# A change to a kernel

A Trainium2 kernel in raw Bass. Each change is traced through the code before it is run; then its result is given, and at the end why.

## The inputs

From the reference program:

~~~python
kernel_name = 'mk_adaln_d1_jaxref_r8_6d157e'
~~~

The reference program's inputs, by name, type and shape:

~~~text
L0_attn_x: float32 [2, 1024, 128]
L0_attn_Wk: float32 [128, 128]
L0_attn_Wq: float32 [128, 128]
L0_attn_Wv: float32 [128, 128]
L0_attn_Wo: float32 [128, 128]
L0_attn_bo: float32 [128]
L0_attn_kln_w: float32 [8]
L0_attn_kln_b: float32 [8]
L0_attn_qln_w: float32 [8]
L0_attn_qln_b: float32 [8]
L0_ffn_router_w: float32 [128, 8]
L0_ffn_w1: float32 [8, 128, 512]
L0_ffn_b1: float32 [8, 512]
L0_ffn_w2: float32 [8, 512, 128]
L0_ffn_b2: float32 [8, 128]
L0_c: float32 [2, 128]
L0_wmod: float32 [128, 768]
~~~

## The kernel

This version passes the check below. Parts that the changes do not touch are left out, as marked.

~~~python
from contextlib import ExitStack
import concourse.bass as bass
from concourse import mybir
F32 = mybir.dt.float32
BF16 = mybir.dt.bfloat16
I32 = mybir.dt.int32
U32 = mybir.dt.uint32
ALU = mybir.AluOpType
ACT = mybir.ActivationFunctionType
AX = mybir.AxisListType
P = 128
EPS = 1e-5
NEG = -1e30
FAR = 1e6
Q_PART = [0, 0, 1, 0, 2, 1]
K_PART = [0, 1, 0, 2, 0, 1]
TERMS = len(Q_PART)
SAFE = 64.0
BF16_ONES = 1.0 + 0x3F80 / 2.0 ** 23
def adaln_block(nc, x, Wk, Wq, Wv, Wo, bo, kln_w, kln_b, qln_w, qln_b,
                router_w, w1, b1, w2, b2, c, wmod, out):
    B, T, D = x.shape
    HD = kln_w.shape[0]
    H = D // HD
    E = router_w.shape[1]
    F = w1.shape[2]
    FC = F // P
    NT = T // P
    TT = B * NT
    CAP = B * T // E
    NS = E * CAP
    SPE = CAP // P
    NP = H // 2
    SCALE = 1.0 / float(HD) ** 0.5
    XW = D + 4
    assert D == P and HD == 8 and E == 8 and NT == 8 and T * 4 == 8 * 512
    KM = 2 * TERMS * HD
    ON_POOL = (Q_PART.count(2) + K_PART.count(2))
    STACK_DMAS = [2 * TERMS - ON_POOL, 2 * TERMS]
    ALL_QUERIES = [[(0, 0, 4)], [(0, 4, 4)], [(1, 1, 3), (3, 3, 1)], [(1, 4, 4)],
                   [(2, 2, 2), (6, 6, 2)], [(2, 4, 4)], [(3, 4, 4)], [(4, 4, 4)], [(5, 5, 3), (7, 7, 1)]]
    FIRST_HALF = [[(0, 0, 4)], [(1, 1, 3), (3, 3, 1)], [(2, 2, 2)]]
    SECOND_HALF = [[(0, 4, 4)], [(1, 4, 4)], [(2, 4, 4)], [(3, 4, 4)], [(4, 4, 4)], [(5, 5, 3), (7, 7, 1)],
                   [(6, 6, 2)]]
    ROUNDS = ([(0, p, ALL_QUERIES, 0, NT) for p in range(NP)]
              + [(1, p, FIRST_HALF, 0, NT // 2) for p in range(NP)]
              + [(1, p, SECOND_HALF, NT // 2, NT // 2) for p in range(NP)])
    NR = len(ROUNDS)
    NU = [len(r[2]) for r in ROUNDS]
    FIRST = [sum(NU[:r]) for r in range(NR + 1)]
    WHERE = [(r, u) for r in range(NR) for u in range(NU[r])]
    TOTAL = len(WHERE)
    TOKEN_UNIT = {9: 4, 3: 1, 7: 5}
    def masked(n):
        r, u = WHERE[n]
        return any(j == i0 for j, i0, _ in ROUNDS[r][2][u])
    def width(n):
        r, u = WHERE[n]
        return sum(count for _, _, count in ROUNDS[r][2][u]) * P
    STAGES = TT // 4
    STEPS = ["turn", "project", "modulate", "turn_h", "logits", "counts"]
    ORDER = [(0, "turn"), (1, "turn"), (0, "project"), (0, "modulate"), (0, "turn_h"), (0, "logits"),
             (0, "counts"), (1, "project"), (1, "modulate"), (1, "turn_h"), (1, "logits"), (1, "counts"),
             (2, "turn"), (2, "project"), (2, "modulate"), (2, "turn_h"), (2, "logits"), (2, "counts")]
    ORDER += [(3, step) for step in STEPS]
    ON_PE = [step for step in ORDER if step[1] != "modulate"]
    SIDE = {(0, 2): ("parts", 0), (0, 6): ("parts", 1), (1, 2): ("parts", 2), (1, 6): ("parts", 3),
            (2, 2): ("rows", 0), (3, 2): ("bias", 0), (3, 6): ("bias", 1)}
    for item, at in zip(ORDER, ((9, 0), (15, 0), (15, 2), (16, 0), (16, 6), (17, 1), (17, 3), (18, 0), (18, 1),
                                (19, 1), (19, 3), (19, 6), (20, 2), (20, 4), (21, 0), (21, 6), (22, 1), (22, 4))):
        SIDE[at] = item
    assert B == 2 and NT == 8 and STAGES == 4 and len(set(SIDE)) == len(SIDE)
    ROUTER_EXP = {(17, 5): 0, (20, 0): 1, (22, 5): 2}
    SCATTERS = {18: 3, 19: 1, 20: 3, 21: 1, 22: 2, 23: 2}
    UNITS = [(half, e) for half in range(SPE) for e in range(E)]
    GROUP = E // 2
    NY = 4
    assert SPE == 2
    xs_dram = nc.dram_tensor("dispatched", [NS, XW], F32, kind="Internal").ap()
    xl_dram = nc.dram_tensor("dispatched_last", [NS, XW], F32, kind="Internal").ap()
    out_rows = out.rearrange("b t d -> (b t) d")
    with ExitStack() as ctx:
        def sb(name, shape, dt=F32):
            return ctx.enter_context(nc.sbuf_tensor(name, shape, dt))
        def ps(name, shape):
            return ctx.enter_context(nc.psum_tensor(name, shape, F32))
        def sem(name):
            return ctx.enter_context(nc.semaphore(name))
        psS = [ps("psS0", [P, 2, 512]), ps("psS1", [P, 2, 512])]
        psO = [ps("psO0", [P, 512]), ps("psO1", [P, 512])]
        psN = ps("psN", [P, 512])
        psM = ps("psM", [P, 512])
        ident = sb("ident", [P, P])
        onesb = sb("onesb", [P, P], BF16)
        upper = sb("upper", [P, P], BF16)
        e8 = sb("e8", [HD, P])
        mask = sb("mask", [P, T])
        desc8 = sb("desc8", [P, NT, E])
        tokid = sb("tokid", [P, TT])
        zeros = sb("zeros", [P, XW * SPE])
        epsc = sb("epsc", [P, 1])
        warm = sb("warm", [P, 1])
        xt = sb("xt", [P, TT, D])
        wst = sb("wst", [P, 2, D])
        wmean = sb("wmean", [P, 2 * H])
        wcen = sb("wcen", [P, 2, D])
        wqk = sb("wqk", [P, 2, D])
        wv = sb("wv", [P, D])
        wo = sb("wo", [P, D])
        bob = sb("bob", [P, D])
        lnr = sb("lnr", [4, HD])
        lnb = sb("lnb", [1, 4, HD])
        crow = sb("crow", [B, D])
        wm = sb("wm", [P, 6 * D])
        rw = sb("rw", [P, E])
        b1r = sb("b1r", [E, F])
        ownr = sb("ownr", [1, 2, P])
        own = sb("own", [P, 2])
# ... lines 119 to 125 left out
        modc = sb("modc", [P, 2, B])
        modr = sb("modr", [P, B, 4, D])
        gsign = sb("gsign", [P, B, 2, D])
        wog = sb("wog", [P, B, D])
# ... lines 130 to 133 left out
        bst = sb("bst", [P, NT, 6])
        mv = sb("mv", [P, NT, 2])
        nw = sb("nw", [P, 4, NT])
        xn = sb("xn", [P, NT, D])
        hT = sb("hT", [P, T])
# ... lines 139 to 154 left out
        NPB = 4
# ... lines 156 to 159 left out
        attnT = sb("attnT", [P, T])
        h2 = sb("h2", [P, NT, XW])
        h2T = attnT
        rt = sb("rt", [P, 4, NT, E])
        ro = sb("ro", [P, 8, NT])
        oh = sb("oh", [P, STAGES, 4, E], BF16)
        ohs32 = sb("ohs32", [P, 3, E])
        ohsum = sb("ohsum", [P, 3, E], BF16)
# ... lines 168 to 170 left out
        w2s = w12[:, E * F:2 * E * F].rearrange("p (e f) -> p e f", e=E)
        xe = sb("xe", [P, SPE, E, XW])
        xl = stack[1][:, :, :, :].rearrange("p a h t -> p (a h t)").bitcast(F32)[:, 0:SPE * E * XW].rearrange(
            "p (s e w) -> p s e w", s=SPE, e=E)
        back = sb("back", [P, SPE, E], U32)
# ... lines 176 to 201 left out
        g_ch = sem("g_ch")
        n_mv = sem("n_mv")
        n_std = sem("n_std")
        n_f = sem("n_f")
        n_a = sem("n_a")
# ... lines 207 to 252 left out
        t_pe = sem("t_pe")
        t_v = sem("t_v")
        t_s = sem("t_s")
        t_l = sem("t_l")
        t_e = sem("t_e")
        z_d = sem("z_d")
        d_d = [sem(f"d_d{r}") for r in range(STAGES)]
        x_d = [sem(f"x_d{i}") for i in range(2 * SPE)]
        x_l = [sem(f"x_l{i}") for i in range(2 * SPE)]
# ... lines 262 to 275 left out
        K_POOL = 5
        block = ctx.enter_context(nc.Block())
        def read_flag(engine, word, name):
            register = engine.alloc_register(name)
            engine.reg_load(register, word[0:1, 0:1])
            return engine.snap(register)
        def stack_part(engine, b, part, placed, sides=(0, 1)):
            for a in sides:
                order = (Q_PART, K_PART)[a]
                for n in range(TERMS):
                    if order[n] == part:
                        engine.dma_start(stack[b][2 * HD * n:2 * HD * (n + 1), a, :, :],
                                         parts[:, a, part, :]).then_inc(placed, 16)
        @block.sync
        def _(sp):
            sp.dma_start(crow[:, :], c).then_inc(l_small, 16)
            sp.dma_start(xt[:, 0:NT, :], x[0].rearrange("(t p) d -> p t d", p=P)).then_inc(l_x[0], 16)
            for n, v in enumerate((qln_w, qln_b, kln_w, kln_b)):
                sp.dma_start(lnr[n:n + 1, :], v.rearrange("(a s) -> a s", a=1)).then_inc(l_small, 16)
# ... lines 295 to 301 left out
            for b in range(1, B):
                sp.dma_start(xt[:, b * NT:(b + 1) * NT, :],
                             x[b].rearrange("(t p) d -> p t d", p=P)).then_inc(l_x[b], 16)
            sp.dma_start(wo[:, :], Wo).then_inc(l_late, 16)
            sp.dma_start(bob[:, :], bo.partition_broadcast(P)).then_inc(l_late, 16)
            sp.dma_start(rw[:, :], router_w).then_inc(l_late, 16)
            def stack_shift(b):
                sp.wait_ge(m_p, 3 * (b + 1))
                for n in range(3):
                    at = KM + 2 * n
                    sp.dma_start(stack[b][at:at + 2, 0, :, :], mparts[:, n, :]).then_inc(m_d[b], 16)
            sp.wait_ge(k_st[0], 1)
            sp.wait_ge(q_r, 3)
# ... lines 315 to 340 left out
            def write_result(r):
                sp.wait_ge(t_v, ORDER.index((r, "project")) + 1)
                b, t0 = divmod(4 * r, NT)
                sp.dma_start(out[b].rearrange("(t p) d -> p t d", p=P)[:, t0:t0 + 4, :],
                             xt[:, 4 * r:4 * r + 4, :]).then_inc(f_o, 16)
            def read_rows(rows, into, half, done):
                for g in range(2):
                    experts = slice(GROUP * g, GROUP * (g + 1))
                    sp.dma_start(into[:, half, experts, :], rows.rearrange(
                        "(e s p) w -> p s e w", s=SPE, p=P)[:, half, experts, :]).then_inc(done[2 * half + g], 16)
            for r in range(STAGES - 1):
                write_result(r)
            for r in range(STAGES - 1):
                sp.wait_ge(d_d[r], 16 * 4)
            for half in range(SPE):
                read_rows(xs_dram, xe, half, x_d)
# ... lines 357 to 359 left out
            wait_for_last = read_flag(sp, late, "late")
            write_result(STAGES - 1)
            with sp.If(wait_for_last != 0):
                sp.wait_ge(d_d[STAGES - 1], 16 * 4)
                read_rows(xl_dram, xl, 0, x_l)
            sp.wait_ge(d_d[STAGES - 1], 16 * 4)
            read_rows(xl_dram, xl, 1, x_l)
            for i in range(NY):
                sp.wait_ge(y_d[i], 16 * len(UNITS) // NY)
        @block.gpsimd
        def _(pool):
            chain = [0]
            def link(ins):
                chain[0] += 1
                ins.then_inc(g_ch, 1)
                pool.wait_ge(g_ch, chain[0])
            def fill_stack(b):
                for a, value in enumerate((0.0, BF16_ONES)):
                    ins = nc.gpsimd.memset(stack[b][:, a, :, :].rearrange("p h t -> p (h t)").bitcast(F32), value)
                ins.then_inc(k_st[b], 1)
# ... lines 380 to 403 left out
            nc.gpsimd.iota(desc8[:, :, :], pattern=[[0, NT], [-1, E]], base=E, channel_multiplier=0,
                           allow_small_or_imprecise_dtypes=True).then_inc(v_set, 1)
            nc.gpsimd.iota(tokid[:, :], pattern=[[P, TT]], base=0, channel_multiplier=1,
                           allow_small_or_imprecise_dtypes=True).then_inc(v_set, 1)
            def third_parts():
                for n in range(4):
                    half, a = divmod(n, 2)
                    pool.wait_ge(q_2, n + 1)
                    nc.gpsimd.tensor_tensor(parts[:, a, 2, 512 * half:512 * half + 512], res[:, n % 2, :],
                                            parts[:, a, 1, 512 * half:512 * half + 512],
                                            ALU.subtract).then_inc(q_3, 1)
            def scatter(t):
                stage = t // 4
                if t % 4 == 0:
                    pool.wait_ge(t_v, ORDER.index((stage, "counts")) + 1)
                nc.gpsimd.indirect_dma_start(
                    out=(xl_dram if stage == STAGES - 1 else xs_dram)[:, :],
                    out_offset=bass.IndirectOffsetOnAxis(ap=slot[:, t:t + 1], axis=0),
                    in_=h2[:, t % NT, :], in_offset=None, bounds_check=NS - 1,
                    oob_is_err=False).then_inc(d_d[stage], 16)
            def mask_units():
                sent = 0
                for n in range(TOTAL):
                    r, u = WHERE[n]
                    if masked(n):
                        pool.wait_ge(s_exp, n + 1)
                        at = 0
                        for j, i0, count in ROUNDS[r][2][u]:
                            if j == i0:
                                v = pbuf[n % NPB][:, :, at:at + P]
                                ins = nc.gpsimd.affine_select(
                                    out=v, in_=v, compare_op=ALU.is_ge, fill=0.0, base=0,
                                    pattern=[[0, 2], [1, P]], channel_multiplier=-1)
                            at += count * P
                        ins.then_inc(s_mask, 1)
                    if u == NU[r] - 1 and r in SCATTERS:
# ... lines 440 to 449 left out
            for t in range(mask_units(), TT):
                scatter(t)
            pool.wait_ge(f_o, 16 * STAGES)
            for n, (half, e) in enumerate(UNITS):
                pool.wait_ge(x_i, n // GROUP + 1)
# ... lines 455 to 461 left out
        def _(act):
            act.wait_ge(c_cp, 1)
            nc.scalar.activation(silu[:, 0, :], cT[:, :], ACT.Exp, scale=-1.0).then_inc(c_exp, 1)
            def token_std(count, tiles):
                act.wait_ge(n_mv, count)
                nc.scalar.activation(nw[:, 0, tiles], mv[:, tiles, 1], ACT.Sqrt, bias=epsc[:, :]).then_inc(n_std, 1)
            act.wait_ge(c_ep, 1)
            nc.scalar.activation(warm[:, :], epsc[:, :], ACT.Sqrt).then_inc(a_ch, 1)
            def normalise(b, half):
                act.wait_ge(n_f, b + 1)
                for t in range(4 * half, 4 * half + 4):
                    ins = nc.scalar.activation(xn[:, t, :], xt[:, b * NT + t, :], ACT.Identity,
                                               bias=nw[:, 1, t:t + 1], scale=nw[:, 3, t:t + 1])
                ins.then_inc(n_a, 1)
            token_std(1, slice(0, NT))
            normalise(0, 1)
            act.wait_ge(c_modc, 1)
            def router_exp(stage):
                act.wait_ge(t_l, stage + 1)
                tiles = slice(4 * (stage % 2), 4 * (stage % 2) + 4)
                nc.scalar.activation(rt[:, 1, tiles, :], rt[:, 0, tiles, :], ACT.Exp).then_inc(t_e, 1)
            def modulate(b, half, src):
                act.wait_ge(n_T, 2 * b + half + 1)
                if b:
                    act.wait_ge(q_mm, 4)
                    act.wait_ge(v_mm, 2)
                nc.scalar.activation(hT[:, 512 * half:512 * half + 512], src[:, :], ACT.Identity,
                                     bias=modc[:, 0, b:b + 1], scale=modc[:, 1, b:b + 1]).then_inc(n_h, 1)
# ... lines 490 to 505 left out
            def copy_v(b, src):
                for n in range(2):
                    act.wait_ge(v_mm, 2 * b + n + 1)
                    t0 = b * NT + 4 * n
                    nc.scalar.activation(v9[:, t0:t0 + 4, :, 0:HD],
                                         src[n][:, :].rearrange("p (t h s) -> p t h s", t=4, h=H),
                                         ACT.Copy).then_inc(v_cp, 1)
            def second(n):
                half, a = divmod(n, 2)
                act.wait_ge(q_r, n + 1)
                nc.scalar.activation(parts[:, a, 1, 512 * half:512 * half + 512], res[:, n % 2, :],
                                     ACT.Copy).then_inc(q_2, 1)
            for half in range(2):
                modulate(0, half, (psN, psM)[half])
            token_std(2, slice(0, NT))
            squares(0)
            copy_v(0, psO)
# ... lines 523 to 545 left out
            for n in range(TOTAL):
                w = width(n)
                if n < B:
                    act.wait_ge(c_mr, n + 1)
                    nc.scalar.activation(modr[:, n, :, :].rearrange("p a d -> p (a d)"), psO[n][:, :],
                                         ACT.Copy).then_inc(c_mc, 1)
                act.wait_ge(s_mm, n + 1)
                if n >= NPB:
                    act.wait_ge(s_pv, n - NPB + 1)
                nc.scalar.activation(pbuf[n % NPB][:, :, 0:w], psS[n % 2][:, :, 0:w], ACT.Exp).then_inc(s_exp, 1)
                if WHERE[n] in ROUTER_EXP:
                    router_exp(ROUTER_EXP[WHERE[n]])
            act.wait_ge(a_ch, 2)
            nc.scalar.activation(warm[:, :], epsc[:, :], ACT.Sqrt).then_inc(a_ch, 1)
            token_std(3, slice(4, NT))
            act.wait_ge(a_ch, 3)
            nc.scalar.activation(warm[:, :], epsc[:, :], ACT.Exp).then_inc(a_ch, 1)
            router_exp(STAGES - 1)
            for n, (half, e) in enumerate(UNITS):
                act.wait_ge(x_i, n // GROUP + 1)
                if n >= NY:
                    act.wait_ge(y_cp, n - NY + 1)
                nc.scalar.activation(yw[:, n % NY, :], modr[:, 0, 3, :], ACT.Copy,
                                     scale=xe[:, half, e, D + 1:D + 2]).then_inc(w_a, 1)
                act.wait_ge(h_mm, 2 * n + 1)
# ... lines 571 to 577 left out
        def _(dve):
            chain = [0]
            V = nc.vector
            def link(ins):
                chain[0] += 1
                ins.then_inc(v_ch, 1)
                dve.wait_ge(v_ch, chain[0])
            def rsqrt(v, scale, a, y, t, r):
                link(V.tensor_scalar(a, v, scale, EPS, ALU.mult, ALU.add))
                link(V.tensor_scalar(t.bitcast(I32), a.bitcast(I32), 1, None, ALU.arith_shift_right))
                link(V.tensor_scalar(y.bitcast(I32), t.bitcast(I32), -1.0, float(0x5f3759df), ALU.mult, ALU.add))
                for i in range(3):
                    link(V.tensor_tensor(t, y, y, ALU.mult))
                    link(V.scalar_tensor_tensor(out=t, in0=a, scalar=-0.5, in1=t, op0=ALU.mult, op1=ALU.mult))
                    link(V.scalar_tensor_tensor(out=(r if i == 2 else y), in0=t, scalar=1.5, in1=y,
                                                op0=ALU.add, op1=ALU.mult))
            def tile_stats(src, tiles):
                for t in tiles:
                    ins = V.bn_stats(bst[:, t, :], src(t))
                link(ins)
            def tile_moments(tiles):
                for t in tiles:
                    ins = V.bn_aggr(mv[:, t, :], bst[:, t, :])
                return ins
            def tile_rstd(tiles, count):
                tile_moments(tiles).then_inc(n_mv, 1)
                dve.wait_ge(n_std, count)
                link(V.reciprocal(nw[:, 3, tiles.start:tiles.stop], nw[:, 0, tiles.start:tiles.stop]))
            def tile_rsqrt(t0, t1):
                link(tile_moments(range(t0, t1)))
                rsqrt(mv[:, t0:t1, 1], 1.0, *(nw[:, i, t0:t1] for i in range(4)))
            def offsets():
                V.scalar_tensor_tensor(out=nw[:, 1, :], in0=mv[:, :, 0], scalar=-1.0, in1=nw[:, 3, :],
                                       op0=ALU.mult, op1=ALU.mult).then_inc(n_f, 1)
            V.memset(epsc[:, :], EPS).then_inc(c_ep, 1)
# ... lines 613 to 618 left out
            dve.wait_ge(l_x[0], 16)
            tile_stats(lambda t: xt[:, t, :], range(NT))
            dve.wait_ge(c_exp, 1)
            link(V.tensor_scalar(silu[:, 1, :], silu[:, 0, :], 1.0, None, ALU.add))
            link(V.reciprocal(silu[:, 2, :], silu[:, 1, :]))
            V.tensor_tensor(sT[:, :], cT[:, :], silu[:, 2, :], ALU.mult).then_inc(c_silu, 1)
            tile_rstd(range(NT), 1)
            offsets()
            for t in range(4):
                ins = V.tensor_scalar(xn[:, t, :], xt[:, t, :], mv[:, t, 0:1], nw[:, 3, t:t + 1],
                                      ALU.subtract, ALU.mult)
            ins.then_inc(n_xn, 1)
            dve.wait_ge(c_mod, 1)
            V.tensor_copy(modc[:, 0, :], psM[:, 64:64 + B])
            V.tensor_scalar(modc[:, 1, :], psM[:, 64 + B:64 + 2 * B], 1.0, None, ALU.add)
            V.tensor_scalar(lncol[:, 0:2], psM[:, 72:74], SCALE, None, ALU.mult)
            V.tensor_copy(lncol[:, 2:4], psM[:, 74:76]).then_inc(c_modc, 1)
            V.tensor_copy(own[:, :], psM[:, 76:78]).then_inc(c_own, 1)
# ... lines 637 to 649 left out
            dve.wait_ge(n_a, 1)
            tile_stats(lambda t: xt[:, NT + t, :], range(NT))
            tile_moments(range(NT)).then_inc(n_mv, 1)
            dve.wait_ge(n_std, 2)
            link(V.reciprocal(nw[:, 3, :], nw[:, 0, :]))
            offsets()
            def sums(b):
                for n in range(4):
                    dve.wait_ge(q_sq, 4 * b + n + 1)
                    V.tensor_reduce(var[:, n, :].rearrange("p (c h) -> p c h", h=NP),
                                    sq[:, n % 2, :].rearrange("p (c s h) -> p c h s", s=HD, h=NP),
                                    AX.X, ALU.add).then_inc(q_var, 1)
            def rstds(b, half):
                dve.wait_ge(q_std, 2 * b + half + 1)
                cols = slice(128 * half, 128 * half + 128)
                link(V.reciprocal(rstd[:, cols], std[:, cols]))
            def scaled(n, src):
                V.tensor_tensor(
                    qkn[:, 2 * n:2 * n + 2, :, :].rearrange("p t a (g s h) -> p (t a g) s h", g=2, s=HD),
                    src.rearrange("p (c s h) -> p c s h", s=HD, h=NP),
                    rstd[:, 64 * n:64 * n + 64].rearrange("p (c o h) -> p c o h", o=1, h=NP).to_broadcast(
                        [P, 8, HD, NP]), ALU.mult).then_inc(q_n, 1)
# ... lines 672 to 676 left out
            for n in range(4):
# ... lines 678 to 681 left out
                if n >= 2:
                    dve.wait_ge(q_3, n - 1)
                V.tensor_tensor(res[:, n % 2, :], qkf[:, n % 2, :], first, ALU.subtract).then_inc(q_r, 1)
            dve.wait_ge(l_late, 16 * 7)
            w_, b_ = lnb[:, 0:4:2, :], lnb[:, 1:4:2, :]
# ... lines 687 to 697 left out
            link(V.scalar_tensor_tensor(out=bsum[:, 1:2], in0=bsum[:, 1:2], scalar=-1.0, in1=bsum[:, 1:2],
                                        op0=ALU.mult, op1=ALU.max))
            link(V.tensor_scalar(bsum[:, 1:2], bsum[:, 1:2], SCALE, None, ALU.mult))
            link(V.scalar_tensor_tensor(out=bsum[:, 0:1], in0=bsum[:, 0:1], scalar=1.0 / SCALE, in1=bsum[:, 1:2],
                                        op0=ALU.mult, op1=ALU.add))
# ... lines 703 to 705 left out
            link(V.tensor_scalar(bsum[:, 6:7], bsum[:, 7:8], SAFE, -1.0, ALU.is_le, ALU.mult))
            V.tensor_scalar(flag[:, :], bsum[:, 6:7], 1.0, None, ALU.add).then_inc(c_fl, 1)
            dve.wait_ge(c_silu, 1)
            for b in range(B):
                ins = V.tensor_copy(silub[:, b, :], sT[:, b:b + 1].to_broadcast([P, P]))
            ins.then_inc(c_sb, 1)
            def split(n):
# ... lines 713 to 723 left out
                link(V.tensor_copy(first, qkf[:, n % 2, :]))
                link(V.tensor_tensor(res[:, n % 2, :], qkf[:, n % 2, :], first, ALU.subtract))
                link(V.tensor_copy(second, res[:, n % 2, :]))
                V.tensor_tensor(third, res[:, n % 2, :], second, ALU.subtract).then_inc(b_3, 1)
            def mod_rows():
                dve.wait_ge(c_mc, B)
                for b in range(B):
                    V.tensor_scalar(modr[:, b, 2, :], modr[:, b, 2, :], 1.0, None, ALU.add)
                    for i, a in enumerate((0, 3)):
                        ins = V.tensor_scalar(gsign[:, b, i, :], modr[:, b, a, :], 0.0, 2.0, ALU.is_ge, ALU.mult)
                link(ins)
                for b in range(B):
                    for a in (0, 3):
                        ins = V.scalar_tensor_tensor(out=modr[:, b, a, :], in0=modr[:, b, a, :], scalar=-1.0,
                                                     in1=modr[:, b, a, :], op0=ALU.mult, op1=ALU.max)
                link(ins)
                for b in range(B):
                    for a in (0, 3):
                        ins = V.tensor_scalar(modr[:, b, a, :], modr[:, b, a, :], 0.25, None, ALU.max)
                link(ins)
                for b in range(B):
                    for i, a in enumerate((0, 3)):
                        ins = V.scalar_tensor_tensor(out=modr[:, b, a, :], in0=gsign[:, b, i, :], scalar=-1.0,
                                                     in1=modr[:, b, a, :], op0=ALU.add, op1=ALU.mult)
                link(ins)
                for b in range(B):
                    V.tensor_tensor(wog[:, b, :], wo[:, :], modr[:, b, 0, :], ALU.mult)
                    ins = V.tensor_tensor(bog[:, b, :], bob[:, :], modr[:, b, 0, :], ALU.mult)
                ins.then_inc(c_modc, 1)
            def add_bias(b):
                dve.wait_ge(c_modc, 2)
                xs = xt[:, b * NT:(b + 1) * NT, :]
                link(V.tensor_tensor(xs, xs, bog[:, b:b + 1, :].to_broadcast([P, NT, D]), ALU.add))
            def own_rows(b, p, buffer, cols):
                for g in range(2):
                    ins = V.tensor_scalar(qz[:, buffer, g, cols], stack[b][:, 0, p, cols], own[:, g:g + 1], None,
                                          ALU.mult)
                return ins
            def lay_q(r):
                b, p, _, t0, count = ROUNDS[r]
                if p == 0 and t0 == 0:
                    dve.wait_ge(st_d[b], 16 * STACK_DMAS[b])
                    dve.wait_ge(st_g, 16 * ON_POOL)
                if r >= 2:
                    dve.wait_ge(s_mm, FIRST[r - 1])
                own_rows(b, p, r % 2, slice(t0 * P, (t0 + count) * P)).then_inc(q_z, 1)
            def lay_first():
                dve.wait_ge(c_own, 1)
                dve.wait_ge(st_d[0], 16 * STACK_DMAS[0])
                dve.wait_ge(st_g, 16 * ON_POOL)
                own_rows(0, 0, 0, slice(0, T // 2)).then_inc(q_z0, 1)
            m_chain = [0]
            def m_link(ins):
                m_chain[0] += 1
                ins.then_inc(m_ch, 1)
                dve.wait_ge(m_ch, m_chain[0])
            def lay_pair(b, p):
                if p == 0:
                    dve.wait_ge(st_d[b], 16 * STACK_DMAS[b])
                    dve.wait_ge(st_g, 16 * ON_POOL)
                own_rows(b, p, p % 2, slice(0, T)).then_inc(m_z, 1)
            def maxima(b):
                dve.wait_ge(v_set, 4)
# ... lines 787 to 803 left out
                                               in0=psS[m % 2][:, :, :].rearrange("p a c -> p (a c)")[:, 0:w],
                                               in1=mask[:, T - w:T], scale=1.0, scalar=-3e38,
                                               op0=ALU.add, op1=ALU.max,
                                               accum_out=mx[:, i, g * NP + p:g * NP + p + 1]).then_inc(m_rd, 1)
                for half in range(2):
                    dve.wait_ge(m_T, 2 * b + half + 1)
                    if b == 0:
                        dve.wait_ge(q_r, 4)
                        dve.wait_ge(q_2, 4)
                        dve.wait_ge(q_3, 4)
                    else:
                        dve.wait_ge(b_3, 4)
                    V.tensor_scalar(negm[:, 512 * half:512 * half + 512],
                                    (psN, psM)[half][0:H, :], -1.0, None, ALU.mult).then_inc(m_cp, 1)
                dve.wait_ge(m_cp, 2 * b + 2)
                dve.wait_ge(st_d[b], 16 * STACK_DMAS[b])
                dve.wait_ge(st_g, 16 * ON_POOL)
                V.tensor_copy(mparts[:, 0, :], negm[:, :]).then_inc(m_p, 1)
                dve.wait_ge(m_p, 3 * b + 1)
                m_link(V.tensor_tensor(mres[:, :], negm[:, :], mparts[:, 0, :], ALU.subtract))
                V.tensor_copy(mparts[:, 1, :], mres[:, :]).then_inc(m_p, 1)
                dve.wait_ge(m_p, 3 * b + 2)
                V.tensor_tensor(mparts[:, 2, :], mres[:, :], mparts[:, 1, :], ALU.subtract).then_inc(m_p, 1)
                dve.wait_ge(m_d[b], 16 * 3)
            def copy_sums(r):
                t0, count = ROUNDS[r][3:]
                cols = slice(t0 // 2 * P, (t0 + count) // 2 * P)
                dve.wait_ge(s_pv, FIRST[r + 1])
                if r >= 2:
                    dve.wait_ge(o_mm, r - 1)
                V.tensor_copy(ots[:, r % 2, cols], psO[r % 2][:, cols]).then_inc(o_cp, 1)
            def divide(r):
                b, p, _, t0, count = ROUNDS[r]
                dve.wait_ge(o_mm, r + 1)
                if r == NP:
                    dve.wait_ge(t_pe, 1)
                if r == 2 * NP:
                    dve.wait_ge(t_pe, 2)
                tiles = slice(t0, t0 + count)
                v = psN[:, :].rearrange("p (t g r) -> p t g r", t=NT, g=2)[:, tiles]
                link(V.reciprocal(rl[:, r % 2, tiles, :], v[:, :, :, HD]))
                V.tensor_tensor(attn[:, tiles, 2 * HD * p:2 * HD * (p + 1)].rearrange("p t (g s) -> p t g s", g=2),
                                v[:, :, :, 0:HD],
                                rl[:, r % 2, tiles, :].rearrange("p t (g o) -> p t g o", o=1).to_broadcast(
                                    [P, count, 2, HD]), ALU.mult).then_inc(o_n, 1)
            def router(stage, step):
                index = ORDER.index((stage, step))
                b = stage // 2
                h0 = 4 * (stage % 2)
                t0 = 4 * stage
                tiles = slice(h0, h0 + 4)
                if step != "modulate":
                    dve.wait_ge(t_pe, ON_PE.index((stage, step)) + 1)
                if step in ("turn", "turn_h"):
                    V.tensor_copy(attnT[:, P * h0:P * h0 + 512], psM[:, :]).then_inc(t_v, 1)
                if step == "project":
                    xs = xt[:, t0:t0 + 4, :].rearrange("p t d -> p (t d)")
                    V.tensor_tensor(xs, xs, psM[:, :], ALU.add).then_inc(t_v, 1)
                    dve.wait_ge(t_v, index + 1)
                    tile_stats(lambda t: xt[:, t0 + t - h0, :], range(h0, h0 + 4))
                    if stage == STAGES - 1:
                        tile_rstd(range(h0, h0 + 4), 3)
                    else:
                        tile_rsqrt(h0, h0 + 4)
                if step == "modulate":
                    if stage >= 2:
                        dve.wait_ge(d_d[stage - 2], 16 * 4)
                    for t in range(4):
                        ins = V.scalar_tensor_tensor(out=h2[:, h0 + t, 0:D], in0=xt[:, t0 + t, :],
                                                     scalar=mv[:, h0 + t, 0:1], in1=modr[:, b, 2, :],
                                                     op0=ALU.subtract, op1=ALU.mult)
                    link(ins)
                    for t in range(h0, h0 + 4):
                        V.scalar_tensor_tensor(out=h2[:, t, 0:D], in0=h2[:, t, 0:D], scalar=nw[:, 3, t:t + 1],
                                               in1=modr[:, b, 1, :], op0=ALU.mult, op1=ALU.add)
                    link(V.memset(h2[:, tiles, D:XW], 0.0))
                    V.tensor_scalar(h2[:, tiles, D], tokid[:, t0:t0 + 4], 1.0, None, ALU.add).then_inc(t_v, 1)
                if step == "logits":
                    lg = psM[:, 0:4 * E].rearrange("p (t e) -> p t e", e=E)
                    link(V.tensor_reduce(ro[:, 0, tiles], lg, AX.X, ALU.max))
                    V.tensor_tensor(rt[:, 0, tiles, :], lg,
                                    ro[:, 0, tiles].rearrange("p (t o) -> p t o", o=1).to_broadcast([P, 4, E]),
                                    ALU.subtract).then_inc(t_l, 1)
                    dve.wait_ge(t_l, stage + 1)
                    link(V.scalar_tensor_tensor(out=rt[:, 2, tiles, :], in0=rt[:, 0, tiles, :], scalar=0.0,
                                                in1=desc8[:, tiles, :], op0=ALU.is_ge, op1=ALU.mult))
                    link(V.tensor_reduce(ro[:, 1, tiles], rt[:, 2, tiles, :], AX.X, ALU.max))
                    V.tensor_tensor(oh[:, stage, :, :], desc8[:, tiles, :],
                                    ro[:, 1, tiles].rearrange("p (t o) -> p t o", o=1).to_broadcast([P, 4, E]),
                                    ALU.is_equal).then_inc(t_v, 1)
                    if stage + 1 < STAGES:
                        dve.wait_ge(t_v, index + 1)
                        link(V.tensor_reduce(ohs32[:, stage, :], oh[:, stage, :, :].rearrange("p t e -> p e t"),
                                             AX.X, ALU.add))
                        if stage:
                            link(V.tensor_tensor(ohs32[:, stage, :], ohs32[:, stage, :], ohs32[:, stage - 1, :],
                                                 ALU.add))
                        V.tensor_copy(ohsum[:, stage, :], ohs32[:, stage, :]).then_inc(t_s, 1)
                if step == "counts" and stage == STAGES - 2:
                    link(V.tensor_scalar(few[:, 0, :], psM[0:1, 128:128 + E], -1.0, None, ALU.mult))
                    link(V.tensor_reduce(few[:, 1, 0:1], few[:, 0, :], AX.X, ALU.max))
                    link(V.tensor_scalar(few[:, 1, 1:2], few[:, 1, 0:1], -float(P), -1.0, ALU.is_le, ALU.mult))
                    V.tensor_scalar(late[:, :], few[:, 1, 1:2], 1.0, None, ALU.add).then_inc(c_f2, 1)
                if step == "counts":
                    dve.wait_ge(t_e, stage + 1)
                    cnt = psM[:, 64:64 + 4 * E].rearrange("p (t e) -> p t e", e=E)
                    link(V.tensor_reduce(ro[:, 2, tiles], rt[:, 1, tiles, :], AX.X, ALU.add))
                    V.reciprocal(ro[:, 3, tiles], ro[:, 2, tiles])
                    link(V.tensor_tensor(rt[:, 3, tiles, :], cnt, oh[:, stage, :, :], ALU.mult))
                    link(V.tensor_reduce(ro[:, 4, tiles], rt[:, 3, tiles, :], AX.X, ALU.add))
                    link(V.tensor_scalar(ro[:, 5, tiles], ro[:, 4, tiles], float(CAP), None, ALU.is_le))
                    V.tensor_copy(h2[:, tiles, D + 1 + b], ro[:, 3, tiles])
                    link(V.scalar_tensor_tensor(out=ro[:, 6, tiles], in0=ro[:, 1, tiles], scalar=-float(CAP),
                                                in1=ro[:, 4, tiles], op0=ALU.mult, op1=ALU.add))
                    link(V.scalar_tensor_tensor(out=ro[:, 7, tiles], in0=ro[:, 5, tiles], scalar=-FAR,
                                                in1=ro[:, 6, tiles], op0=ALU.mult, op1=ALU.add))
                    V.tensor_scalar(slot[:, t0:t0 + 4], ro[:, 7, tiles], FAR + E * CAP - 1, None,
                                    ALU.add).then_inc(t_v, 1)
            def add_last(group):
                half, g = divmod(group, 2)
                experts = slice(GROUP * g, GROUP * (g + 1))
                dve.wait_ge(x_l[group], 16)
                V.tensor_tensor(xe[:, half, experts, :], xe[:, half, experts, :], xl[:, half, experts, :],
                                ALU.add).then_inc(x_s[half], 1)
                dve.wait_ge(x_s[half], g + 1)
            def number(group):
                half, g = divmod(group, 2)
                experts = slice(GROUP * g, GROUP * (g + 1))
                dve.wait_ge(x_d[group], 16)
                if half == 1:
                    add_last(group)
                V.tensor_scalar(none[:, half, experts], xe[:, half, experts, D], 0.0, FAR, ALU.is_le,
                                ALU.mult).then_inc(x_n, 1)
                dve.wait_ge(x_n, group + 1)
                V.scalar_tensor_tensor(out=back[:, half, experts], in0=xe[:, half, experts, D], scalar=-1.0,
                                       in1=none[:, half, experts], op0=ALU.add, op1=ALU.max).then_inc(x_i, 1)
            def take(n):
                dve.wait_ge(x_T, n + 1)
                if n >= 2:
                    dve.wait_ge(h_mm, 2 * (n - 1))
                V.tensor_copy(xeT[:, n % 2, :], psO[n % 2][:, 0:P]).then_inc(x_cp, 1)
# ... lines 945 to 956 left out
            with dve.If(general != 0):
                maxima(0)
                lay_first()
            own_rows(0, 0, 0, slice(T // 2, T)).then_inc(q_z, 1)
            lay_q(1)
            def side(r, units):
                for u in units:
                    kind, k = SIDE.get((r, u), (None, 0))
                    if kind == "parts":
                        split(k)
                    elif kind == "rows":
                        mod_rows()
                    elif kind == "bias":
                        add_bias(k)
                    elif kind is not None:
                        router(kind, k)
            for r in range(NR):
# ... lines 974 to 990 left out
            for step in STEPS:
                router(STAGES - 1, step)
                if step == "modulate":
                    with dve.If(wait_for_last == 0):
# ... lines 995 to 1006 left out
            def finish(n):
                half, e = UNITS[n]
                dve.wait_ge(y_mm, n + 1)
                if n == 0:
                    dve.wait_ge(l_b2, 16)
                if n >= NY:
                    dve.wait_ge(y_d[n % NY], 16 * (n // NY))
                link(V.tensor_tensor(ye[:, n % NY, :], (psN, psM)[n % 2][:, 0:D], b2b[:, e, :], ALU.add))
                V.tensor_tensor(ye[:, n % NY, :], ye[:, n % NY, :], yw[:, n % NY, :], ALU.mult).then_inc(y_cp, 1)
            def factor(n):
                half, e = UNITS[n]
                dve.wait_ge(w_a, n + 1)
                link(V.scalar_tensor_tensor(out=yw[:, n % NY, :], in0=modr[:, 1, 3, :],
                                            scalar=xe[:, half, e, D + 2:D + 3], in1=yw[:, n % NY, :],
                                            op0=ALU.mult, op1=ALU.add))
# ... lines 1022 to 1038 left out
        def _(pe):
            T_ = nc.tensor
# ... lines 1041 to 1064 left out
            ins.then_inc(n_T, 1)
            def project_qk(dst, t0):
                for t in range(2):
                    at = (t0 + t) * P
                    ins = T_.matmul(dst[:, 256 * t:256 * t + 256], hT[:, at:at + P],
                                    wqk[:, :, :].rearrange("p a d -> p (a d)"), start=True, stop=True)
                return ins
            def project_v(dst, t0):
                for t in range(4):
                    at = (t0 + t) * P
                    ins = T_.matmul(dst[:, P * t:P * t + P], hT[:, at:at + P], wv[:, :], start=True, stop=True)
                return ins
            def transpose_qk(dst, half, a):
                for t in range(4):
                    ins = T_.transpose(dst[:, P * t:P * t + P], qkn[:, 4 * half + t, a, :], ident[:, :])
                return ins
# ... lines 1081 to 1109 left out
            def modulation_rows(b):
                pe.wait_ge(c_sb, 1)
                T_.matmul(psO[b][:, :], silub[:, b, :], wm[:, 2 * D:6 * D], start=True, stop=True).then_inc(c_mr, 1)
            def transpose_parts(n):
                half, a = divmod(n, 2)
                pe.wait_ge(q_n, 4 + 2 * half + 2)
                if n == 0:
                    pe.wait_ge(v_cp, 4)
                else:
                    pe.wait_ge(b_v, n)
                transpose_qk(psM, half, a).then_inc(b_pe, 1)
# ... lines 1121 to 1155 left out
            def scores(n):
# ... lines 1157 to 1166 left out
                elif u == 0:
                    pe.wait_ge(q_z, r + 1)
                at = 0
                for j, i0, cnt in units[u]:
                    w = cnt * P
                    for g in range(2):
                        ins = T_.matmul(psS[n % 2][:, g, at:at + w], stack[b][:, 1, p, j * P:j * P + P],
                                        qz[:, r % 2, g, i0 * P:i0 * P + w], start=True, stop=True)
                    at += w
                ins.then_inc(s_mm, 1)
            def values(n):
# ... lines 1178 to 1182 left out
                if u == 0:
# ... lines 1184 to 1186 left out
                    if r >= 2:
                        pe.wait_ge(o_cp, r - 1)
                at = 0
                for j, i0, cnt in units[u]:
                    for par in range(2):
# ... lines 1192 to 1195 left out
                        for g in range(2):
                            r0 = 64 * par + 32 * g
                            src = pbuf[n % NPB][:, g, :].rearrange("p (t c) -> p t c", c=P)
                            a0 = at // P + tiles[0] - i0
                            dst = psO[r % 2][r0:r0 + HD + 1, tiles[0] // 2 * P:(tiles[0] // 2 + k) * P]
                            ins = T_.matmul(dst, v9[:, b * NT + j, 2 * p + g, :],
                                            src[:, a0:a0 + 2 * k - 1:2, :],
                                            start=(u == 0), stop=(u == len(units) - 1), skip_group_check=True,
                                            tile_position=(0, r0))
                    at += cnt * P
                ins.then_inc(s_pv, 1)
            def to_tokens(n):
                pe.wait_ge(o_cp, n + 1)
                if n == 0:
                    pe.wait_ge(v_cp, 4)
                else:
                    pe.wait_ge(o_n, n)
                t0, count = ROUNDS[n][3:]
                for i in range(t0 // 2, (t0 + count) // 2):
                    ins = T_.transpose(psN[:, P * i:P * i + P], ots[:, n % 2, P * i:P * i + P], ident[:, :])
                ins.then_inc(o_mm, 1)
            def router(stage, step):
                if step == "modulate":
                    return
                b = stage // 2
                h0 = 4 * (stage % 2)
                index = ORDER.index((stage, step))
                if index:
                    pe.wait_ge(t_v, index)
                else:
                    pe.wait_ge(b_v, 4)
                if step in ("turn", "turn_h"):
                    src = attn if step == "turn" else h2
                    if step == "turn":
                        pe.wait_ge(o_n, (NP, NP, 2 * NP, 3 * NP)[stage])
                    for t in range(4):
                        ins = T_.transpose(psM[:, P * t:P * t + P], src[:, h0 + t, 0:D], ident[:, :])
                if step == "project":
                    pe.wait_ge(c_modc, 2)
                    for t in range(4):
                        at = (h0 + t) * P
                        ins = T_.matmul(psM[:, P * t:P * t + P], attnT[:, at:at + P], wog[:, b, :],
                                        start=True, stop=True)
                if step == "logits":
                    for t in range(4):
                        at = (h0 + t) * P
                        ins = T_.matmul(psM[:, E * t:E * t + E], h2T[:, at:at + P], rw[:, :],
                                        start=True, stop=True)
                if step == "counts":
                    pe.wait_ge(v_set, 2)
                    counts = psM[:, 64:64 + 4 * E]
                    T_.matmul(counts, upper[:, :], oh[:, stage, :, :].rearrange("p t e -> p (t e)"),
                              start=True, stop=False, skip_group_check=True)
                    if stage:
                        pe.wait_ge(t_s, stage)
                        T_.matmul(counts, onesb[:, :],
                                  ohsum[:, stage - 1:stage, :].to_broadcast([P, 4, E]),
                                  start=False, stop=False, skip_group_check=True)
                    for t in range(3):
                        ins = T_.matmul(psM[:, 64 + E * (t + 1):64 + 4 * E], onesb[:, :],
                                        oh[:, stage, t:t + 1, :].to_broadcast([P, 3 - t, E]), start=False,
                                        stop=t == 2, skip_group_check=True)
                    if stage == STAGES - 2:
                        pe.wait_ge(t_s, stage + 1)
                        ins = T_.matmul(psM[:, 128:128 + E], onesb[:, :], ohsum[:, stage, :], start=True, stop=True)
                ins.then_inc(t_pe, 1)
# ... lines 1262 to 1266 left out
            def rows_T(n):
                half, e = UNITS[n]
                pe.wait_ge(x_i, n // GROUP + 1)
                if n < 2:
                    pe.wait_ge(o_cp, NR)
                else:
                    pe.wait_ge(x_cp, n - 1)
                T_.transpose(psO[n % 2][:, 0:P], xe[:, half, e, 0:D], ident[:, :]).then_inc(x_T, 1)
# ... lines 1275 to 1327 left out
            def outputs(n):
                e = UNITS[n][1]
                pe.wait_ge(h_a, n + 1)
                pe.wait_ge(h_v, n + 1)
                if n < 2:
                    pe.wait_ge(t_v, len(ORDER))
                else:
                    pe.wait_ge(y_cp, n - 1)
                for f in range(FC):
                    ins = T_.matmul((psN, psM)[n % 2][:, 0:D], hid[:, n % 2, f, :], w2s[:, e, D * f:D * f + D],
                                    start=(f == 0), stop=(f == FC - 1))
                ins.then_inc(y_mm, 1)
# ... lines 1340 to 1347 left out
_INS = ["L0_attn_x", "L0_attn_Wk", "L0_attn_Wq", "L0_attn_Wv", "L0_attn_Wo", "L0_attn_bo", "L0_attn_kln_w",
        "L0_attn_kln_b", "L0_attn_qln_w", "L0_attn_qln_b", "L0_ffn_router_w", "L0_ffn_w1", "L0_ffn_b1",
        "L0_ffn_w2", "L0_ffn_b2", "L0_c", "L0_wmod"]
def kernel(**inputs):
# ... lines 1352 to 1357 left out
    for name in _INS:
        a = _np.ascontiguousarray(inputs[name])
        arrays[f"in_{name}"] = a
        args.append(nc.dram_tensor(f"in_{name}", a.shape, _mybir.dt.from_np(a.dtype), kind="ExternalInput").ap())
    shape = inputs["L0_attn_x"].shape
    args.append(nc.dram_tensor("out_0", shape, _mybir.dt.float32, kind="ExternalOutput").ap())
# ... lines 1364 to 1367 left out
~~~

## The check

Each version is built for the chip and then run in the instruction-level simulator with its race detector on. The run must end, and the outputs must be finite and agree with the reference within bounds. A version can fail by a data race, a semaphore race, a deadlock, NaN or inf, wrong values, a read of memory that it has not written, or a refusal by the build. The simulator fills memory that was never written with NaN and refuses most reads of bytes that still belong to an earlier tile.

## Change 1, to the kernel above

~~~diff
--- before.py
+++ after.py
@@ -66,8 +66,7 @@
     ON_PE = [step for step in ORDER if step[1] != "modulate"]
     SIDE = {(0, 2): ("parts", 0), (0, 6): ("parts", 1), (1, 2): ("parts", 2), (1, 6): ("parts", 3),
             (2, 2): ("rows", 0), (3, 2): ("bias", 0), (3, 6): ("bias", 1)}
-    for item, at in zip(ORDER, ((9, 0), (15, 0), (15, 2), (16, 0), (16, 6), (17, 1), (17, 3), (18, 0), (18, 1),
-                                (19, 1), (19, 3), (19, 6), (20, 2), (20, 4), (21, 0), (21, 6), (22, 1), (22, 4))):
+    for item, at in zip(ORDER, ((9, 0), (15, 0), (15, 2), (15, 4), (16, 6), (17, 1), (17, 3), (18, 0), (18, 1),(19, 1), (19, 3), (19, 6), (20, 2), (20, 4), (21, 0), (21, 6), (22, 1), (22, 4))):
         SIDE[at] = item
     assert B == 2 and NT == 8 and STAGES == 4 and len(set(SIDE)) == len(SIDE)
     ROUTER_EXP = {(17, 5): 0, (20, 0): 1, (22, 5): 2}
@@ -846,6 +845,18 @@
                                 v[:, :, :, 0:HD],
                                 rl[:, r % 2, tiles, :].rearrange("p t (g o) -> p t g o", o=1).to_broadcast(
                                     [P, count, 2, HD]), ALU.mult).then_inc(o_n, 1)
+            def centre(stage):
+                if stage >= 2:
+                    dve.wait_ge(d_d[stage - 2], 16 * 4)
+                h0, t0 = 4 * (stage % 2), 4 * stage
+                tiles = slice(h0, h0 + 4)
+                V.memset(h2[:, tiles, D:XW], 0.0)
+                for t in range(4):
+                    ins = V.scalar_tensor_tensor(out=h2[:, h0 + t, 0:D], in0=xt[:, t0 + t, :],
+                                                 scalar=mv[:, h0 + t, 0:1], in1=modr[:, stage // 2, 2, :],
+                                                 op0=ALU.subtract, op1=ALU.mult)
+                link(ins)
+                V.tensor_scalar(h2[:, tiles, D], tokid[:, t0:t0 + 4], 1.0, None, ALU.add)
             def router(stage, step):
                 index = ORDER.index((stage, step))
                 b = stage // 2
@@ -862,22 +873,21 @@
                     dve.wait_ge(t_v, index + 1)
                     tile_stats(lambda t: xt[:, t0 + t - h0, :], range(h0, h0 + 4))
                     if stage == STAGES - 1:
-                        tile_rstd(range(h0, h0 + 4), 3)
+                        tile_moments(range(h0, h0 + 4)).then_inc(n_mv, 1)
+                        dve.wait_ge(n_mv, 3)
+                        centre(stage)
+                        dve.wait_ge(n_std, 3)
+                        link(V.reciprocal(nw[:, 3, tiles], nw[:, 0, tiles]))
                     else:
                         tile_rsqrt(h0, h0 + 4)
                 if step == "modulate":
-                    if stage >= 2:
-                        dve.wait_ge(d_d[stage - 2], 16 * 4)
-                    for t in range(4):
-                        ins = V.scalar_tensor_tensor(out=h2[:, h0 + t, 0:D], in0=xt[:, t0 + t, :],
-                                                     scalar=mv[:, h0 + t, 0:1], in1=modr[:, b, 2, :],
-                                                     op0=ALU.subtract, op1=ALU.mult)
-                    link(ins)
+                    if stage < STAGES - 1:
+                        centre(stage)
                     for t in range(h0, h0 + 4):
-                        V.scalar_tensor_tensor(out=h2[:, t, 0:D], in0=h2[:, t, 0:D], scalar=nw[:, 3, t:t + 1],
-                                               in1=modr[:, b, 1, :], op0=ALU.mult, op1=ALU.add)
-                    link(V.memset(h2[:, tiles, D:XW], 0.0))
-                    V.tensor_scalar(h2[:, tiles, D], tokid[:, t0:t0 + 4], 1.0, None, ALU.add).then_inc(t_v, 1)
+                        ins = V.scalar_tensor_tensor(out=h2[:, t, 0:D], in0=h2[:, t, 0:D],
+                                                     scalar=nw[:, 3, t:t + 1], in1=modr[:, b, 1, :],
+                                                     op0=ALU.mult, op1=ALU.add)
+                    ins.then_inc(t_v, 1)
                 if step == "logits":
                     lg = psM[:, 0:4 * E].rearrange("p (t e) -> p t e", e=E)
                     link(V.tensor_reduce(ro[:, 0, tiles], lg, AX.X, ALU.max))
~~~

### Trace

1. The diff, hunk by hunk.
   - The SIDE table: the fourth position in the zip with ORDER changes from (16, 0) to (15, 4). The other positions keep their values.
   - New `centre(stage)`: waits on d_d[stage - 2], memsets h2[:, tiles, D:XW], does the four mean-subtract products into h2[..., 0:D], links, then writes column D from tokid.
   - `router` "project", last stage: `tile_rstd` is expanded, with a wait on n_mv and `centre(stage)` between the moments and the n_std wait.
   - `router` "modulate": calls `centre` only for stages 0 to 2. The final products carry the t_v increment, and the linked memset and the tokid write leave this place.

2. The geometry behind the SIDE keys. D = 128 and HD = 8 give H = 16 and NP = 8. ROUNDS is then rounds 0..7 with ALL_QUERIES, rounds 8..15 with FIRST_HALF and rounds 16..23 with SECOND_HALF. `NU = [len(r[2]) for r in ROUNDS]` gives 9 units for 0..7. FIRST_HALF has the lists [(0,0,4)], [(1,1,3),(3,3,1)] and [(2,2,2)], so NU is 3 for 8..15. SECOND_HALF has seven lists, so NU is 7 for 16..23. The keys of TOKEN_UNIT, 9, 3 and 7, agree.

3. Which item moved? ORDER runs (0,turn), (1,turn), (0,project), (0,modulate), (0,turn_h), so index 3 is (0,"modulate"). Its key is now (15, 4). Round 15 has units 0, 1 and 2 only. The old key (16, 0) named a real unit, and so do (9,0), (15,0), (15,2), (16,6), (17,1) and every later key, whose second number is at most 6. Only (15, 4) names a unit that WHERE does not contain.

4. Does anything catch this while the kernel is built? The assert has `len(set(SIDE)) == len(SIDE)`, which holds for any dictionary. It does not compare a key with NU, so the build goes on.

5. Who would execute the item? On the vector queue, `side(r, units)` does `for u in units: kind, k = SIDE.get((r, u), (None, 0))`. A key whose unit is not among the passed units is skipped silently. The calls of `side` lie in left-out lines 974 to 990. If they walk the units of the round, u never reaches 4 for r = 15. A fixed range beyond NU[r] would reach it, but no printed line shows one. The final loop, `for step in STEPS: router(STAGES - 1, step)`, covers stage 3 only and cannot make up for a missing stage 0 step.

6. What follows if (0,"modulate") is skipped? The vector increments of t_v are one for (0,turn), one for (1,turn) and one for (0,project), total 3. The project step waits `t_v, index + 1` = 3, which passes. The next vector item is (0,"turn_h") at (16, 6), with `dve.wait_ge(t_pe, ON_PE.index((stage, step)) + 1)`. ON_PE begins (0,turn), (1,turn), (0,project), (0,turn_h), so the wait is for 4.

7. Can the tensor engine supply the fourth t_pe? Its router for (0,"turn_h") has index = 4 and runs `pe.wait_ge(t_v, index)`, a wait for t_v to reach 4. The printed increments of t_v all sit in the vector router, and the next one comes after the t_pe wait of step 6. The tensor engine therefore holds at t_v = 3 and the vector engine at t_pe = 3. Each waits on the other, and later vector work cannot pass the wait on its own queue. The run stops there, before the skipped step could show as NaN in h2.

8. If the item did run in round 15 after (0,project), would it be sound? modr is written by `mod_rows` at (2, 2). xt is ready after the t_v wait in project, and mv and nw after the linked `tile_rsqrt`. h2 has no earlier reader at stage 0. The early position does no harm to its data.

9. `centre` at stage 3. The n_mv increments are the stats for b = 0, for b = 1 and this one, so `dve.wait_ge(n_mv, 3)` orders the bn_aggr writes before the scalar reads of mv. ScalarE meanwhile runs `token_std(3, slice(4, NT))`, reading mv[:, 4:8, 1] and writing nw[:, 0, 4:8]. `centre` only reads mv and does not touch nw. The n_std wait still precedes the reciprocal, and the link holds nw[:, 3] for the products.

10. Does the earlier d_d[1] wait close a cycle? SCATTERS over rounds 18 to 21 is 3 + 1 + 3 + 1 = 8, so tokens 0 to 7 are scattered by round 21. They need t_v only up to (1,"counts"), which is earlier in ORDER. The stage 3 project comes in the final loop, or after those rounds, so d_d[1] = 64 does not depend on it. mask_units is partly left out, but the printed counts suffice.

11. Overlap inside h2. The memset covers D:XW and the products cover 0:D, which are disjoint. The link on the last product follows the memset in the same in-order vector queue before tokid + 1 goes to column D. The Trainium skill's VectorE page warns that same-engine read-after-write needs a semaphore. The final products read h2[:, t, 0:D] behind that link, so the warning is met. The t_v increment on the last product comes after the column D write in the queue, and "counts" writes D + 1 + b much later, past further waits. The tensor read of old h2 tiles 4..7 at (1,"turn_h") ended before its t_pe wait on the vector side.

12. Operands: all are fp32 in SBUF, in forms already used, with the same shapes. Stages 0 to 2 call `centre` after their rsqrt link, and xt and mv are unchanged in between. No new semaphore is introduced.

13. Weighing. The `centre` rearrangement closes everywhere. The SIDE key (15, 4) addresses a fifth unit in a three-unit round, so the printed tables drop (0,"modulate"). The tensor engine then waits for t_v = 4 while the vector engine waits for t_pe = 4. The remaining doubt is the hidden range passed to `side`. The forecast is a hang at stage 0 "turn_h".

Verdict before the run: it deadlocks (chance of passing: 15 in 100).

### Result

The version deadlocked.

~~~text
DeadlockException: Deadlock detected!
simulate(): machine quiescent with 28 timeline(s) still parked — deadlock:
  core 0 I-144: parked on SemWait { wait: SyncWait { sync_type: semaphore, id: 174, ant_name: Some("t_v"), wait_mode: sem_ge_imm, wait_value: Some(8), wait_reg: None }, receive_overhead_ns: 0 }
  core 0 I-2569: parked on SemWait { wait: SyncWait { sync_type: semaphore, id: 173, ant_name: Some("t_pe"), wait_mode: sem_ge_imm, wait_value: Some(4), wait_reg: None }, receive_overhead_ns: 7 }
  core 0 I-389: parked on SemWait { wait: SyncWait { sync_type: semaphore, id: 167, ant_name: Some("s_exp"), wait_mode: sem_ge_imm, wait_value: Some(108), wait_reg: None }, receive_overhead_ns: 35 }
[cut]
~~~

## Trying a fix

Steps 3 and 7 found it: I-2569 waits for t_pe at 4, the vector queue's (0, "turn_h"). I-144 waits for t_v at 8, matching write_result(1). I-389 waits for s_exp at 108. The message is cut. Key (15, 4) must name a real unit after (15, 2).

~~~diff
--- before.py
+++ after.py
@@ -67,5 +67,5 @@
     SIDE = {(0, 2): ("parts", 0), (0, 6): ("parts", 1), (1, 2): ("parts", 2), (1, 6): ("parts", 3),
             (2, 2): ("rows", 0), (3, 2): ("bias", 0), (3, 6): ("bias", 1)}
-    for item, at in zip(ORDER, ((9, 0), (15, 0), (15, 2), (15, 4), (16, 6), (17, 1), (17, 3), (18, 0), (18, 1),(19, 1), (19, 3), (19, 6), (20, 2), (20, 4), (21, 0), (21, 6), (22, 1), (22, 4))):
+    for item, at in zip(ORDER, ((9, 0), (15, 0), (15, 2), (16, 0), (16, 6), (17, 1), (17, 3), (18, 0), (18, 1),(19, 1), (19, 3), (19, 6), (20, 2), (20, 4), (21, 0), (21, 6), (22, 1), (22, 4))):
         SIDE[at] = item
     assert B == 2 and NT == 8 and STAGES == 4 and len(set(SIDE)) == len(SIDE)
~~~

Round 16 has seven units, so (16, 0) is reached after project and before turn_h at (16, 6). The modulate step supplies the fourth t_v increment, and the tensor engine can supply t_pe = 4. The centre rearrangement stays. Its writes now run for the first time, so a race hidden behind the hang could show, but the linked products and the n_mv wait cover its reads. Chance of passing: 91 in 100.

The patched version passed the check.

The pass confirms that (16, 0) cures the fault: "modulate" runs again and its t_v increment returns. It also bears out the rearranged `centre` as the simulator checks it; the patched version was not run on a chip. The patch gives up the changed position of (0, "modulate") and nothing else of the change. Every other key in the zip with ORDER already names a unit that its round has.

## Why change 1 failed

The rule comes from the code: `side` runs an item only when the units it is given include the item's key, and the assert, which holds for any dictionary, never compares a key with NU. Before the change, (16, 0) protected these lines: it names a real unit that lies between (0, "project") and (0, "turn_h"). A chip would hang as well: the Trainium skill's page on debugging hangs names unsatisfiable semaphore waits as a cause.

The trace in hindsight. The forecast was right. Step 3 decided it by comparing (15, 4) with the three units of round 15, and steps 6 and 7 followed it to the pair of waits at 4. Step 5 rested on left-out lines for the range passed to `side`. The deadlock, and the pass once that key alone was changed, settle that doubt. Step 10 rested partly on the hidden part of `mask_units`. The rearranged `centre`, examined in steps 9 to 12, stays as it was in the patched version, so the check found nothing against it. The trace named no second fault, and the runs showed none.

To carry over. When a schedule table keyed by (round, unit) is edited, compare each new key with the number of units in that round. An assert on key uniqueness does not catch a key that no loop visits, and the skipped step's semaphore increment goes missing with it.
